# A change to a kernel

A Trainium2 kernel in raw Bass. Each change is traced through the code before it is run; then its result is given, and at the end why.

## The inputs

From the reference program:

~~~python
kernel_name = 'mk_adj_preln_d4_adj_r2_be23f4'
~~~

The reference program's inputs, by name, type and shape:

~~~text
x: float32 [16, 512, 384]
adj: bool [16, 512, 512]
L0_gnn_W: float32 [12, 384, 32]
L0_gnn_b: float32 [32]
L0_gnn_w_src: float32 [12, 32, 1]
L0_gnn_w_dst: float32 [12, 32, 1]
L0_gnn_H_w: float32 [384, 384]
L0_gnn_H_b: float32 [384]
L1_gnn_Wq: float32 [384, 384]
L1_gnn_bq: float32 [384]
L1_gnn_Wk: float32 [384, 384]
L1_gnn_bk: float32 [384]
L1_gnn_Wv: float32 [384, 384]
L1_gnn_bv: float32 [384]
L1_gnn_Wf: float32 [384, 384]
L1_gnn_bf: float32 [384]
L2_gnn_W: float32 [12, 384, 32]
L2_gnn_b: float32 [32]
L2_gnn_w_src: float32 [12, 32, 1]
L2_gnn_w_dst: float32 [12, 32, 1]
L2_gnn_H_w: float32 [384, 384]
L2_gnn_H_b: float32 [384]
L3_gnn_W: float32 [12, 384, 32]
L3_gnn_b: float32 [32]
L3_gnn_w_src: float32 [12, 32, 1]
L3_gnn_w_dst: float32 [12, 32, 1]
L3_gnn_H_w: float32 [384, 384]
L3_gnn_H_b: float32 [384]
~~~

## The kernel

This version passes the check below. Parts that the changes do not touch are left out, as marked.

~~~python
from contextlib import ExitStack
import concourse.bass as bass
from concourse import mybir
F32 = mybir.dt.float32
F32R = mybir.dt.float32r
BF16 = mybir.dt.bfloat16
U8 = mybir.dt.uint8
ALU = mybir.AluOpType
ACT = mybir.ActivationFunctionType
AX_X = mybir.AxisListType.X
P = 128
B = 16
N = 512
D = 384
NT = N // P
KC = D // P
H = 12
E = D // H
PAIRS = H // 2
MH = 6
MD = D // MH
EPS = 1e-5
NEG = -9000000000000000.0
Q0, Q1, Q2, Q3 = 0, 32, 64, 96
TASKS = 17
T_HNT, T_H = 0, 3
T_HT = (7, 9, 10)
T_Z = (8, 13, 14, 16)
T_D, T_S, T_COL = 11, 12, 15
SLOT_TASKS = ((0, 1, 2), (3, 4), (5, 6), (7, 8, 9, 10), (11, 12, 13), (14, 15, 16))
HC = P // E
ROWS = Q3
UNITS = MH * NT
MPAIRS = MH // 2
MTASKS = (("hT", 0), ("hT", 1), ("hT", 2), ("q", 0), ("v", 0), ("k", 0), ("v", 1), ("q", 1), ("v", 2),
          ("k", 1), ("v", 3), ("q", 2), ("k", 2))
MT = len(MTASKS)
SPLIT = tuple(n for n, (kind, c) in enumerate(MTASKS) if kind in "qk")
TASK_AT = {10: 0, 11: 1, 12: 2, 13: 3, 14: 4, 16: 5, 17: 6, 19: 7, 21: 8, 22: 9}
LATE_AT = {0: 10, 1: 11, 3: 12}
M_FIRST = 6
AT_STATS = 5
TURN = 3
AT_PV = 9 + TURN
OUT_AT = {6: 0, 7: 1, 8: 2, 10: 3}
CUT = 11
def program(nc, x, adj, adj_t, gat_w, gat_bias, gat_ws, wq, wk, wv, wf, mha_bias, mha_bf, out, passes=("g0", "m", "g2")):
    ctx = ExitStack()
    with ctx:
        def sb(name, shape, dt=F32):
            return ctx.enter_context(nc.sbuf_tensor(name, shape, dt))
        def sem(name):
            return ctx.enter_context(nc.semaphore(name))
        xin = sb("xin", [P, 2, NT, D])
        hn = sb("hn", [P, NT, D])
        hnT = sb("hnT", [P, KC, N])
        hn1 = sb("hn1", [P, NT, D])
        skip = sb("skip", [P, 2, NT, D])
        with nc.sbuf_tensor("gate", [P, 2, NT, D], F32) as gate:
            pass
        q_parts = sb("q_parts", [P, MH, N], F32R)
        with nc.sbuf_tensor("vals", [P, 2, NT, H, 64], F32) as vals:
            pass
        k_parts = sb("k_parts", [P, 2, MH, N], F32R)
        hb = sb("hb", [P, NT, D])
        thT = sb("thT", [P, KC, N])
        ucol = sb("ucol", [P, 2, NT, H])
        dcol = sb("dcol", [P, NT, H])
        wts = sb("wts", [P, 2, 2, NT, N])
        accT = sb("accT", [P, 2, N])
        rcp = sb("rcp", [P, NT, 2])
        o1 = sb("o1", [P, 2, NT, D])
        ex = sb("ex", [P, NT, D])
        res = sb("res", [P, NT, D])
        rows = sb("rows", [P, N])
        vrow = sb("vrow", [P, N])
        vparts = sb("vparts", [P, 2, N], F32R)
        maskb = sb("maskb", [P, 2, NT, N], U8)
        wcat = sb("wcat", [P, KC, 2 * D])
        wcol = sb("wcol", [P, KC, 2])
        wsd = sb("wsd", [P, KC, 2, 32])
        wts_row = wts[0:1, :, :, :, :].rearrange("p r a t n -> p (r a t n)")
        biasf = wts_row[:, 0:6 * D].rearrange("p (k d) -> p k d", k=3)
        biasp = wts_row[:, 6 * D:7 * D].bitcast(BF16).rearrange("p (k d) -> p k d", k=1)
        brow = sb("brow", [P, 2 * D], BF16)
        nb1 = sb("nb1", [P, 1])
        onesb = sb("onesb", [P, P], BF16)
        ident = sb("ident", [P, P])
# ... lines 89 to 114 left out
        banks = [ctx.enter_context(nc.psum_tensor(f"bank{i}", [P, 512], F32))[:, :] for i in range(8)]
# ... lines 116 to 141 left out
        task_done = sem("task_done")
        task_free = sem("task_free")
        dmax_done = sem("dmax_done")
        dmax_scaled = sem("dmax_scaled")
# ... lines 146 to 154 left out
        acc_done = sem("acc_done")
# ... lines 156 to 192 left out
        def nodes(ap):
            return ap.rearrange("(t p) d -> p t d", p=P)
        def met(eng):
            eng.sem_inc(waits_met[eng.engine], 1)
        def first_graphs_stored(eng, graphs, n):
            if not isinstance(graphs, int) or graphs > 0:
                eng.wait_ge(stored, (graphs - B + n) * 16 + 1)
        def walk(eng, gat, mha):
            n = 0
            if "g0" in passes:
                gat(0, 0, x, 0)
                n += B
            if "m" in passes:
                mha(out if n else x, n)
                n += B
            if "g2" in passes:
                with eng.Fori(0, 2) as l:
                    gat(l * B + B, l + 1, out, n - B)
# ... lines 211 to 226 left out
        def gat_slots(eng, base, pre, slot, drain):
# ... lines 228 to 230 left out
            with eng.Fori(0, B // 2 - 1) as j:
                for s in range(2):
                    i = base + j * 2 + s
                    for p in range(3, PAIRS):
                        slot(i, s, p, True, 2)
                    for p in range(3):
                        slot(i + 1, 1 - s, p, True, 2)
            for p in range(3, PAIRS):
                slot(base + B - 2, 0, p, True, 1)
            for p in range(PAIRS):
                slot(base + B - 1, 1, p, True, 0)
            drain(base + B - 1, 1)
# ... lines 243 to 245 left out
            def load_mask(s, src):
                sp.dma_start(maskb[:, s], src.rearrange("(t p) n -> p t n", p=P)).then_inc(mask_in[s], 16)
# ... lines 248 to 251 left out
                def turn(i, k, s, more):
                    if more:
                        sp.wait_ge(skip_ready, i + 1)
                        met(sp)
                        sp.dma_start(xin[:, s], nodes(src[k + 2])).then_inc(x_in[s], 16)
                        sp.wait_ge(wts_ready, i * H + H)
                        met(sp)
                        load_mask(s, adj_t[k + 2])
                    sp.wait_ge(res_ready, i + 2)
                    met(sp)
                    sp.dma_start(nodes(out[k]), res[:, :, :]).then_inc(stored, 16)
# ... lines 263 to 273 left out
                def turn(i, s, more):
                    if more:
                        sp.wait_ge(m_hn_ready, i + 1)
                        met(sp)
                        sp.dma_start(xin[:, s], nodes(src[i + 2])).then_inc(x_in[s], 16)
                        sp.wait_ge(m_negm_ready, i + 1)
                        met(sp)
                        load_mask(s, adj[i + 2])
                    sp.wait_ge(m_out_read, i * NT + NT + 1)
                    met(sp)
                    sp.dma_start(nodes(out[i]), res[:, :, :]).then_inc(stored, 16)
                def next_x(i):
                    sp.wait_ge(stored, (i + before) * 16 + 17)
                    met(sp)
                    sp.dma_start(res[:, :, :], nodes(src[i + 1])).then_inc(m_x_in, 16)
# ... lines 289 to 299 left out
        def _(pe):
# ... lines 301 to 304 left out
            def task(i, s, k):
                bank = ring[(s * TASKS + k) % 2]
                if not (isinstance(i, int) and i == 0 and k < 2):
                    pe.wait_ge(task_free, i * TASKS + k - 1)
                if k < T_H:
                    if k == 0:
                        pe.wait_ge(hn_ready, i + 1)
                    for t in range(NT):
                        last = nc.tensor.transpose(bank[:, t * P:(t + 1) * P], hn[:, t, k * P:(k + 1) * P], ident[:, :])
                elif k < T_HT[0] or k in T_Z:
                    is_h = k < T_HT[0]
                    t = k - T_H if is_h else T_Z.index(k)
                    cols = slice(0, D) if is_h else slice(D, 2 * D)
                    if k == T_H:
                        pe.wait_ge(task_free, i * TASKS + T_H)
                    nc.tensor.matmul(bank[:, 0:D], onesb[:, :], brow[:, cols], start=True, stop=False)
                    for c in range(KC):
                        last = nc.tensor.matmul(bank[:, 0:D], hnT[:, c, t * P:(t + 1) * P], wcat[:, c, cols],
                                                start=False, stop=c == KC - 1)
                elif k in T_HT:
                    c = T_HT.index(k)
                    if c == 0:
                        pe.wait_ge(task_free, i * TASKS + k)
                    for t in range(NT):
                        last = nc.tensor.transpose(bank[:, t * P:(t + 1) * P], hb[:, t, c * P:(c + 1) * P], ident[:, :])
                elif k in (T_D, T_S):
                    if k == T_D:
                        pe.wait_ge(task_free, i * TASKS + k)
                    for c in range(KC):
                        last = nc.tensor.matmul(bank[32 * c:32 * c + 32, :], wsd[:, c, int(k == T_D), :], thT[:, c, :],
                                                start=True, stop=True, tile_position=(0, 32 * c))
                else:
                    pe.wait_ge(task_free, i * TASKS + T_D + 1)
                    for t in range(NT):
                        last = nc.tensor.transpose(bank[:, t * P:(t + 1) * P], rows[:, t * P:(t + 1) * P], ident[:, :])
                last.then_inc(task_done, 1)
            def broadcast_v(i, s, a):
                if a == 0:
                    pe.wait_ge(vlo_ready, i + 1)
                if not (isinstance(i, int) and i == 0 and a < 4):
                    pe.wait_ge(wts_ready, i * H + a - 3)
                nc.tensor.matmul(vbc[a % 4][:, :], sel[:, a, :], vparts[:, s, :], start=True, stop=True).then_inc(vbc_done, 1)
            def weighted_sums(i, s, p):
                pe.wait_ge(vals_ready, i + 1)
                pe.wait_ge(wts_ready, i * H + 2 * p + 2)
                if not (isinstance(i, int) and i == 0 and p < 1):
                    pe.wait_ge(acc_free, i * PAIRS + p + 1)
                for t in range(NT):
                    for a in range(2):
                        last = nc.tensor.matmul(acc[64 * a:64 * a + 64, :], vals[:, s, t, 2 * p + a, :],
                                                wts[:, p % 2, a, t, :], start=t == 0, stop=t == NT - 1,
                                                tile_position=(0, 64 * a))
                last.then_inc(acc_done, 1)
            def turn_back(i, p):
                pe.wait_ge(acc_free, i * PAIRS + p + 2)
                if not (isinstance(i, int) and i == 0 and p < 1):
                    pe.wait_ge(o1_ready, i * PAIRS + p + 1)
                for t in range(NT):
                    last = nc.tensor.transpose(back[:, t * P:(t + 1) * P], accT[:, p % 2, t * P:(t + 1) * P], ident[:, :])
                last.then_inc(back_done, 1)
            def gat(base, layer, src, off):
                def pre(i, s):
                    for k in range(TASKS):
                        if k == T_H:
                            pe.wait_ge(w_in, 64 * (layer + 1))
                            pe.wait_ge(bias_done, layer + 1)
                        if k == T_D:
                            pe.wait_ge(wprep_pool, layer + 1)
                            pe.wait_ge(sel_ready, 1)
                        task(i, s, k)
                    broadcast_v(i, s, 0)
                    broadcast_v(i, s, 1)
                def slot(i, s, p, prev, nxt):
                    if p >= 1:
                        weighted_sums(i, s, p - 1)
                    elif prev:
                        weighted_sums(i - 1, 1 - s, PAIRS - 1)
                    if p < PAIRS - 1:
                        broadcast_v(i, s, 2 * p + 2)
                        broadcast_v(i, s, 2 * p + 3)
                    for n, k in enumerate(SLOT_TASKS[p]):
                        if nxt:
                            task(i + 1, 1 - s, k)
                        if n == 0 and p >= 1:
                            turn_back(i, p - 1)
                        elif n == 0 and prev:
                            turn_back(i - 1, PAIRS - 1)
                    if p == PAIRS - 1 and nxt:
                        broadcast_v(i + 1, 1 - s, 0)
                        broadcast_v(i + 1, 1 - s, 1)
                def drain(i, s):
                    weighted_sums(i, s, PAIRS - 1)
                    turn_back(i, PAIRS - 1)
                gat_slots(pe, base, pre, slot, drain)
            def mha(src, before):
                def mtask(i, s, n):
                    kind, c = MTASKS[n]
                    bank = mring[n % 2]
                    if not (isinstance(i, int) and i == 0 and n < 2):
                        pe.wait_ge(m_task_free, i * MT + (n - 1 if n >= 2 else 0))
                        if n < 2:
                            pe.wait_ge(m_split, i * len(SPLIT))
                        elif n - 2 in SPLIT:
                            pe.wait_ge(m_split, i * len(SPLIT) + SPLIT.index(n - 2) + 1)
                    if kind == "hT":
                        if c == 0:
                            pe.wait_ge(m_hn_ready, i + 1)
                        for t in range(NT):
                            last = nc.tensor.transpose(bank[:, t * P:(t + 1) * P], hn[:, t, c * P:(c + 1) * P], ident[:, :])
                    elif kind == "v":
                        for k in range(KC):
                            last = nc.tensor.matmul(bank[:, 0:D], hnT[:, k, c * P:(c + 1) * P], mwv[:, k, :],
                                                    start=k == 0, stop=k == KC - 1)
                    else:
                        w = mwq if kind == "q" else mwk
                        if n == SPLIT[0]:
                            pe.wait_ge(m_task_free, i * MT + KC)
                        for k in range(KC):
                            last = nc.tensor.matmul(bank[:, :], w[:, k, c * P:(c + 1) * P], hnT[:, k, :],
                                                    start=k == 0, stop=k == KC - 1)
                    last.then_inc(m_task_done, 1)
                def score(i, u):
                    h, t = u // NT, u % NT
                    if u % 8 == 0:
                        pe.wait_ge(m_split, i * len(SPLIT) + 2 * (h // 2) + 2)
                        pe.wait_ge(m_k_doubled, i * MPAIRS + h // 2 + 1)
                    if not (isinstance(i, int) and i == 0 and u < 2):
                        pe.wait_ge(m_masked, i * UNITS + u - 1)
                    for part in range(2):
                        last = nc.tensor.matmul(s_ps[u % 2][:, :], q_parts[:, h, t * P:(t + 1) * P], k_parts[:, part, h, :],
                                                start=part == 0, stop=part == 1)
                    last.then_inc(m_score_done, 1)
                def turn_probs(i, u):
                    pe.wait_ge(m_prob_ready, i * UNITS + u + 1)
                    if not (isinstance(i, int) and i == 0 and u < 2):
                        pe.wait_ge(m_probT_ready, i * UNITS + u - 1)
                    for k in range(NT):
                        last = nc.tensor.transpose(pt_ps[u % 2][:, k * P:(k + 1) * P], probs[:, u % 3, k * P:(k + 1) * P], ident[:, :])
                    last.then_inc(m_turned, 1)
                def context(i, s, q):
                    pe.wait_ge(m_probT_ready, i * UNITS + 8 * q + 8)
                    if q == 0:
                        pe.wait_ge(m_task_free, i * MT + MTASKS.index(("v", NT - 1)) + 1)
                    pe.wait_ge(m_ctx_ready, i * MPAIRS + q + 1)
                    for k in range(NT):
                        for a in range(2):
                            h = 2 * q + a
                            last = nc.tensor.matmul(ctx_ps[64 * a:64 * a + 64, :], mv_tile[:, s, k, h * MD:(h + 1) * MD],
                                                    probT[:, (s + q) % 2, a, k, :], start=k == 0, stop=k == NT - 1,
                                                    tile_position=(0, 64 * a))
                    last.then_inc(m_pv_done, 1)
                def project(i, t):
                    if t == 0:
                        pe.wait_ge(m_bias_done, 1)
                        pe.wait_ge(m_ctx_ready, i * MPAIRS + MPAIRS + 1)
                    pe.wait_ge(m_out_read, i * NT + t + 1)
                    nc.tensor.matmul(out_ps[:, 0:D], onesb[:, :], brow[:, 0:D], start=True, stop=False)
                    for c in range(KC):
                        last = nc.tensor.matmul(out_ps[:, 0:D], ctxT[:, c, t * P:(t + 1) * P], mwf[:, c, :],
                                                start=False, stop=c == KC - 1)
                    last.then_inc(m_out_done, 1)
                def pre(i, s):
                    for n in range(M_FIRST):
                        if n == SPLIT[0]:
                            pe.wait_ge(m_scaled, 1)
                        mtask(i, s, n)
                    score(i, 0)
                def at(i, s, u, prev, nxt):
                    if u < UNITS - 1:
                        score(i, u + 1)
                    elif nxt:
                        score(i + 1, 0)
                    if nxt and u in TASK_AT:
                        mtask(i + 1, 1 - s, TASK_AT[u])
                    if prev and u in LATE_AT:
# ... lines 480 to 492 left out
                def drain(i, s):
                    for u in range(UNITS - TURN, UNITS):
                        turn_probs(i, u)
                    context(i, s, 2)
                    for t in range(NT):
                        project(i, t)
# ... lines 499 to 501 left out
        def _(act):
            act.sem_inc(acc_free, 1)
            act.sem_inc(m_ctx_ready, 1)
            def load_first_graph(src, graphs, gat_graphs):
                if not isinstance(gat_graphs, int) or gat_graphs > 0:
                    act.wait_ge(skip_ready, gat_graphs)
                first_graphs_stored(act, graphs, 2)
                met(act)
                act.dma_start(xin[:, 0], nodes(src[0])).then_inc(x_in[0], 16)
            def load_second_graph(src):
                act.dma_start(xin[:, 1], nodes(src[1])).then_inc(x_in[1], 16)
            def normalize(i, s):
                act.wait_ge(nmr_ready, i + 1)
                act.wait_ge(hn_used, i) if not (isinstance(i, int) and i == 0) else None
                for t in range(NT):
                    last = nc.scalar.activation(hn[:, t, :], xin[:, s, t, :], ACT.Relu, bias=nmr[:, t:t + 1], scale=rstd[:, t:t + 1])
                last.then_inc(hn_ready, 1)
            def empty(i, s, k):
                bank = ring[(s * TASKS + k) % 2]
                act.wait_ge(task_done, i * TASKS + k + 1)
                if k < T_H:
                    last = nc.scalar.activation(hnT[:, k, :], bank[:, :], ACT.Copy)
                elif k < T_HT[0]:
                    if k == T_H and not (isinstance(i, int) and i == 0):
                        act.wait_ge(vals_ready, i)
                    last = nc.scalar.activation(hb[:, k - T_H, :], bank[:, 0:D], ACT.Copy)
                elif k in T_Z:
                    if k == T_Z[0] and not (isinstance(i, int) and i == 0):
                        act.wait_ge(res_ready, i)
                    last = nc.scalar.activation(gate[:, s, T_Z.index(k), :], bank[:, 0:D], ACT.Tanh, scale=0.5)
                elif k in T_HT:
                    last = nc.scalar.activation(thT[:, T_HT.index(k), :], bank[:, :], ACT.Tanh, bias=nb1[:, :])
                elif k == T_D:
                    act.wait_ge(dmax_ready, i + 1)
                    last = nc.scalar.activation(rows[0:ROWS, :], bank[0:ROWS, :], ACT.Exp, bias=dm[0:ROWS, 1:2],
                                                scale=slope[0:ROWS, 0:1])
                elif k == T_S:
                    last = nc.scalar.activation(vrow[0:ROWS, :], bank[0:ROWS, :], ACT.Relu, bias=dm[0:ROWS, 0:1])
                else:
                    by_head = bank.rearrange("p (t c r) -> p t c r", t=NT, c=4)
                    for tile, r in ((ucol[:, s, :, :], 0), (dcol[:, :, :], HC), (vals[:, s, :, :, E], HC)):
                        last = nc.scalar.activation(tile.rearrange("p t (c r) -> p t c r", c=KC),
                                                    by_head[:, :, 0:KC, r:r + HC], ACT.Copy)
                last.then_inc(task_free, 1)
                if k == T_S:
                    act.wait_ge(task_free, i * TASKS + T_S + 1)
                    nc.scalar.activation(vrow[0:ROWS, :], vrow[0:ROWS, :], ACT.Exp, scale=-0.8).then_inc(rows_ready, 1)
                    act.wait_ge(rows_ready, i + 1)
                    nc.scalar.activation(vparts[0:ROWS, s, :], vrow[0:ROWS, :], ACT.Copy).then_inc(vhi_ready, 1)
            def copy_acc(i, p):
                act.wait_ge(acc_done, i * PAIRS + p + 1)
                if not (isinstance(i, int) and i == 0 and p < 2):
                    act.wait_ge(back_done, i * PAIRS + p)
                nc.scalar.activation(accT[:, p % 2, :], acc[:, :], ACT.Copy).then_inc(acc_free, 1)
            def exps(i, s):
                act.wait_ge(o1_ready, i * PAIRS + PAIRS + 1)
                if not (isinstance(i, int) and i == 0):
                    act.wait_ge(res_ready, i + 1)
                nc.scalar.activation(ex[:, :, :], o1[:, s, :, :], ACT.Exp, bias=minus1[:, :]).then_inc(exp_done, 1)
            def gat(base, layer, src, off):
# ... lines 562 to 566 left out
                def pre(i, s):
                    if isinstance(i, int) and i == 0:
                        act.wait_ge(const_done, 1)
                        nc.scalar.activation(sel[:, :, :], selF, ACT.Copy).then_inc(sel_ready, 1)
                    normalize(i, s)
                    for k in range(TASKS):
                        if k == T_HT[0]:
                            act.wait_ge(bias_done, layer + 1)
                        if k == T_D:
                            normalize(i + 1, 1 - s)
                            act.wait_ge(vals_cleared, layer + 1)
                        empty(i, s, k)
                def slot(i, s, p, prev, nxt):
                    if p == 2 and prev:
                        exps(i - 1, 1 - s)
                    if p >= 1:
                        copy_acc(i, p - 1)
                    elif prev:
                        copy_acc(i - 1, PAIRS - 1)
                    if nxt:
                        for k in SLOT_TASKS[p]:
                            empty(i + 1, 1 - s, k)
                    if nxt == 2 and p == 5:
                        normalize(i + 2, s)
                def drain(i, s):
                    copy_acc(i, PAIRS - 1)
                    exps(i, s)
                gat_slots(act, base, pre, slot, drain)
            def mha(src, before):
# ... lines 596 to 602 left out
                def normalize(i, s, tiles=range(NT)):
                    act.wait_ge(m_nmr_ready, i + 1)
                    for t in tiles:
                        last = nc.scalar.activation(hn[:, t, :], xin[:, s, t, :], ACT.Relu, bias=nmr[:, t:t + 1], scale=rstd[:, t:t + 1])
                    if tiles[-1] == NT - 1:
                        last.then_inc(m_hn_ready, 1)
# ... lines 609 to 627 left out
                def double_low(i, n):
                    c = MTASKS[n][1]
                    act.wait_ge(m_split, i * len(SPLIT) + SPLIT.index(n) + 1)
                    for a in range(2):
                        own, other = slice(64 * a, 64 * a + 64), slice(64 * (1 - a), 64 * (1 - a) + 64)
                        last = nc.scalar.activation(k_parts[other, 1, 2 * c + a, :],
                                                    k_parts[own, 1, 2 * c + a, :].bitcast(F32), ACT.Copy)
                    last.then_inc(m_k_doubled, 1)
                def exp(i, u):
                    act.wait_ge(m_masked, i * UNITS + u + 1)
                    if not (isinstance(i, int) and i == 0 and u < 3):
                        act.wait_ge(m_prob_ready, i * UNITS + u - 2)
                    r = u % 3
                    nc.scalar.activation(expd[:, r, :], scores[:, r, :], ACT.Exp, bias=nmax[:, r:r + 1], scale=-1.0,
                                         accum_out=rsum[:, r:r + 1]).then_inc(m_exp_done, 1)
                def copy_ctx(i, q):
                    act.wait_ge(m_pv_done, i * MPAIRS + q + 2)
                    if q == 0:
                        act.wait_ge(m_out_done, i * NT + 1)
                    nc.scalar.activation(ctxT[:, q, :], ctx_ps[:, :], ACT.Identity, bias=mbias[:, 2, q:q + 1]).then_inc(m_ctx_ready, 1)
                def pre(i, s):
                    normalize(i, s)
                    for n in range(M_FIRST):
                        if n == SPLIT[0]:
                            act.wait_ge(m_scaled, 1)
                        empty(i, s, n)
                        if MTASKS[n][0] == "k":
                            double_low(i, n)
                def at(i, s, u, prev, nxt):
                    exp(i, u)
                    for due, n in tuple(TASK_AT.items()) + tuple(LATE_AT.items()):
                        if MTASKS[n][0] != "k" or (due + 3) % UNITS != u:
                            continue
                        if n in TASK_AT.values() and due + 3 < UNITS:
                            if nxt:
                                double_low(i + 1, n)
                        elif prev:
                            double_low(i, n)
                    if not prev and u >= 3 and M_FIRST + u - 3 < MT and MTASKS[M_FIRST + u - 3][0] == "k":
                        double_low(i, M_FIRST + u - 3)
                    if nxt and u == AT_STATS + 2:
                        normalize(i + 1, 1 - s, range(2))
                    if nxt and u == AT_STATS + 3:
                        normalize(i + 1, 1 - s, range(2, NT))
                    if nxt and u in TASK_AT:
                        empty(i + 1, 1 - s, TASK_AT[u])
                    if prev and u in LATE_AT:
# ... lines 675 to 684 left out
        def _(dve):
# ... lines 686 to 697 left out
                nc.vector.memset(slope[q:q + HC, :], 0.8)
                nc.vector.memset(low[q:q + 2 * HC, :], -1.0)
            for q in (Q0, Q1):
                nc.vector.memset(onesb[q:q + 1, :], 1.0)
            nc.vector.memset(onesb[Q2:Q2 + 1, :], 1.0).then_inc(const_step, 1)
            dve.wait_ge(const_step, 2)
            for q in (Q0, Q1, Q2):
                last = nc.vector.memset(low[q:q + HC, :], 0.0)
            last.then_inc(const_step, 1)
            def ln_stats(s, loads, n, stats_done, aggr_done, var_done):
                dve.wait_ge(x_in[s], loads)
                for t in range(NT):
                    last = nc.vector.bn_stats(st6[:, t, :], xin[:, s, t, :])
                last.then_inc(stats_done, 1)
                dve.wait_ge(stats_done, n)
                met(dve)
                for t in range(NT):
                    last = nc.vector.bn_aggr(mv[:, t, :], st6[:, t, :])
                last.then_inc(aggr_done, 1)
                dve.wait_ge(aggr_done, n)
                nc.vector.tensor_scalar(veps[:, :], mv[:, :, 1], EPS, None, ALU.add).then_inc(var_done, 1)
            def bias_rows(layer):
                n = [layer * 6]
                def link(ins):
                    n[0] = n[0] + 1
                    ins.then_inc(bias_step, 1)
                    dve.wait_ge(bias_step, n[0])
                dve.wait_ge(w_in, 64 * (layer + 1))
                nc.vector.tensor_scalar(nb1[:, :], nb1[:, :], -1.0, -1.0, ALU.mult, ALU.add)
                link(nc.vector.tensor_scalar(biasf[:, 0, 0:D], biasf[:, 0, 0:D], 1.0, None, ALU.add))
                link(nc.vector.tensor_copy(brow[0:1, :], biasf[:, 0, :]))
                link(nc.vector.tensor_tensor(biasf[:, 1, :], biasf[:, 0, :], brow[0:1, :], ALU.subtract))
                link(nc.vector.tensor_copy(biasp[:, 0, :], biasf[:, 1, :]))
                link(nc.vector.tensor_tensor(biasf[:, 2, :], biasf[:, 1, :], biasp[:, 0, :], ALU.subtract))
                link(nc.vector.tensor_copy(brow[Q1:Q1 + 1, :], biasp[:, 0, :]))
                nc.vector.tensor_copy(brow[Q2:Q2 + 1, :], biasf[:, 2, :]).then_inc(bias_done, 1)
            def neg_mean(i):
                dve.wait_ge(rstd_ready, i + 1)
                nc.vector.scalar_tensor_tensor(out=nmr[:, :], in0=mv[:, :, 0], scalar=-1.0, in1=rstd[:, :],
                                               op0=ALU.mult, op1=ALU.mult).then_inc(nmr_ready, 1)
            def dmax(i, s):
                d_bank = ring[(s * TASKS + T_D) % 2]
                dve.wait_ge(task_done, i * TASKS + T_D + 1)
                nc.vector.tensor_reduce(dm[0:ROWS, 0:1], d_bank[0:ROWS, :], AX_X, ALU.max).then_inc(dmax_done, 1)
                dve.wait_ge(dmax_done, i + 1)
                nc.vector.scalar_tensor_tensor(out=dm[0:ROWS, 1:2], in0=dm[0:ROWS, 0:1], scalar=-1.0, in1=slope[0:ROWS, :],
                                               op0=ALU.mult, op1=ALU.mult).then_inc(dmax_ready, 1)
            def v_low(i, s):
                dve.wait_ge(vhi_ready, i + 1)
                nc.vector.scalar_tensor_tensor(out=vparts[0:ROWS, s, :], in0=vparts[0:ROWS, s, :].bitcast(F32),
                                               scalar=low[0:ROWS, :], in1=vrow[0:ROWS, :],
                                               op0=ALU.mult, op1=ALU.add).then_inc(vlo_ready, 1)
            def values(i, s):
                dve.wait_ge(task_free, i * TASKS + T_COL + 1)
                nc.vector.tensor_tensor(vals[:, s, :, :, 0:E], hb[:, :, :].rearrange("p t (a e) -> p t a e", e=E),
                                        dcol[:, :, :].unsqueeze(3).to_broadcast([P, NT, H, E]),
                                        ALU.mult).then_inc(vals_ready, 1)
            def weights(i, s, a):
                dve.wait_ge(vbc_done, i * H + a + 1)
                if a % 2 == 0 and not (isinstance(i, int) and i == 0 and a < 4):
                    dve.wait_ge(acc_done, i * PAIRS + a // 2 - 1)
                for t in range(NT):
                    last = nc.vector.scalar_tensor_tensor(out=wts[:, a // 2 % 2, a % 2, t, :], in0=vbc[a % 4][:, :],
                                                          scalar=ucol[:, s, t, a:a + 1], in1=maskb[:, s, t, :],
                                                          op0=ALU.max, op1=ALU.mult)
                last.then_inc(wts_ready, 1)
            def divide(i, s, p):
                g = i * PAIRS + p + 1
                b4 = back.rearrange("p (t a c) -> p t a c", t=NT, a=2)
                dve.wait_ge(back_done, g + 1)
                nc.vector.reciprocal(rcp[:, :, :], b4[:, :, :, E]).then_inc(rcp_done, 1)
                dve.wait_ge(rcp_done, g)
                nc.vector.tensor_tensor(o1[:, s, :, 2 * p * E:(2 * p + 2) * E].rearrange("p t (a e) -> p t a e", e=E),
                                        b4[:, :, :, 0:E], rcp[:, :, :].unsqueeze(3).to_broadcast([P, NT, 2, E]),
                                        ALU.mult).then_inc(o1_ready, 1)
            def finish(i, s, off):
                dve.wait_ge(exp_done, i + 1)
                nc.vector.scalar_tensor_tensor(out=ex[:, :, :], in0=ex[:, :, :], scalar=1.0, in1=o1[:, s, :, :],
                                               op0=ALU.min, op1=ALU.max).then_inc(elu_done, 1)
                dve.wait_ge(elu_done, i + 1)
                dve.wait_ge(skip_ready, i + 1)
                nc.vector.tensor_tensor(ex[:, :, :], ex[:, :, :], gate[:, s, :, :], ALU.mult).then_inc(gated, 1)
                dve.wait_ge(gated, i + 1)
                dve.wait_ge(stored, (i + off) * 16 + 1)
                nc.vector.tensor_tensor(res[:, :, :], ex[:, :, :], skip[:, s, :, :], ALU.add).then_inc(res_ready, 1)
            def gat(base, layer, src, off):
                def nth(i, s):
                    return 8 * (i + off - s) + 16
                def pre(i, s):
                    stats(i, s)
                    neg_mean(i)
                    bias_rows(layer)
                    stats(i + 1, 1 - s)
                    neg_mean(i + 1)
                    dve.wait_ge(mask_in[s], nth(i, s))
                    dmax(i, s)
                    v_low(i, s)
                    values(i, s)
                def stats(i, s):
                    ln_stats(s, nth(i, s), i + 1, bn_stats_done, bn_aggr_done, var_ready)
                def slot(i, s, p, prev, nxt):
                    if p == 0 and prev:
                        dve.wait_ge(mask_in[s], nth(i, s))
                    weights(i, s, 2 * p)
                    if p >= 2:
                        divide(i, s, p - 2)
                    elif prev:
                        divide(i - 1, 1 - s, PAIRS + p - 2)
                    if p == 4 and nxt == 2:
                        stats(i + 2, s)
                    if p == 5 and nxt == 2:
                        neg_mean(i + 2)
                    if p == 5 and nxt:
                        v_low(i + 1, 1 - s)
                    weights(i, s, 2 * p + 1)
                    if p == 4 and nxt:
                        dmax(i + 1, 1 - s)
                    if p == 2 and prev:
                        finish(i - 1, 1 - s, off)
                    if p == 5 and nxt:
                        values(i + 1, 1 - s)
                def drain(i, s):
                    divide(i, s, PAIRS - 2)
                    divide(i, s, PAIRS - 1)
                    finish(i, s, off)
                gat_slots(dve, base, pre, slot, drain)
            def mha(src, before):
                def prepare_weights():
                    made = [0]
                    def link(ins):
                        made[0] += 1
                        ins.then_inc(m_bias_step, 1)
                        dve.wait_ge(m_bias_step, made[0])
                    dve.wait_ge(m_w_in, 16 * 5)
                    nc.vector.tensor_scalar(mwq, mwq, 0.125, None, ALU.mult)
                    nc.vector.tensor_scalar(mbias[:, 0, :], mbias[:, 0, :], 0.125, None, ALU.mult).then_inc(m_scaled, 1)
                    dve.wait_ge(m_bf_in, 16)
                    link(nc.vector.tensor_copy(brow[0:1, 0:D], biasf[:, 0, 0:D]))
                    link(nc.vector.tensor_tensor(biasf[:, 1, 0:D], biasf[:, 0, 0:D], brow[0:1, 0:D], ALU.subtract))
                    link(nc.vector.tensor_copy(biasp[:, 0, 0:D], biasf[:, 1, 0:D]))
                    link(nc.vector.tensor_tensor(biasf[:, 2, 0:D], biasf[:, 1, 0:D], biasp[:, 0, 0:D], ALU.subtract))
                    link(nc.vector.tensor_copy(brow[Q1:Q1 + 1, 0:D], biasp[:, 0, 0:D]))
                    nc.vector.tensor_copy(brow[Q2:Q2 + 1, 0:D], biasf[:, 2, 0:D]).then_inc(m_bias_done, 1)
                def stats(i, s):
                    ln_stats(s, 8 * (i + before - s) + 16, i + 1, m_stats_done, m_aggr_done, m_var_ready)
                def neg_mean(i):
                    dve.wait_ge(m_rstd_ready, i + 1)
                    nc.vector.scalar_tensor_tensor(out=nmr[:, :], in0=mv[:, :, 0], scalar=-1.0, in1=rstd[:, :],
                                                   op0=ALU.mult, op1=ALU.mult).then_inc(m_nmr_ready, 1)
                def split(i, n):
                    kind, c = MTASKS[n]
                    bank = mring[n % 2]
                    dve.wait_ge(m_task_free, i * MT + n + 1)
                    for a in range(2):
                        own, other = slice(64 * a, 64 * a + 64), slice(64 * (1 - a), 64 * (1 - a) + 64)
                        if kind == "q":
                            last = nc.vector.scalar_tensor_tensor(out=q_parts[other, 2 * c + a, :], in0=bank[own, :],
                                                                  scalar=mbias[own, 0, c:c + 1],
                                                                  in1=q_parts[own, 2 * c + a, :].bitcast(F32),
                                                                  op0=ALU.add, op1=ALU.subtract)
                        else:
                            last = nc.vector.scalar_tensor_tensor(out=k_parts[own, 1, 2 * c + a, :], in0=bank[own, :],
                                                                  scalar=mbias[own, 1, c:c + 1],
                                                                  in1=k_parts[own, 0, 2 * c + a, :].bitcast(F32),
                                                                  op0=ALU.add, op1=ALU.subtract)
                    last.then_inc(m_split, 1)
                def masked(i, s, u):
                    if u == 0:
                        dve.wait_ge(m_negm_ready, i + 1)
                    dve.wait_ge(m_score_done, i * UNITS + u + 1)
                    if not (isinstance(i, int) and i == 0 and u < 3):
                        dve.wait_ge(m_exp_done, i * UNITS + u - 2)
                    met(dve)
                    r = u % 3
                    nc.vector.tensor_tensor_reduce(out=scores[:, r, :], in0=s_ps[u % 2][:, :], in1=negm[:, s, u % NT, :],
                                                   scale=-1.0, scalar=3e38, op0=ALU.add, op1=ALU.min,
                                                   accum_out=nmax[:, r:r + 1]).then_inc(m_masked, 1)
                def invert(i, u):
                    dve.wait_ge(m_exp_done, i * UNITS + u + 1)
                    if not (isinstance(i, int) and i == 0 and u < 3):
                        dve.wait_ge(m_prob_ready, i * UNITS + u - 2)
                    nc.vector.reciprocal(rinv[:, u % 3:u % 3 + 1], rsum[:, u % 3:u % 3 + 1]).then_inc(m_rinv_ready, 1)
                def copy_probT(i, s, u):
                    h, t = u // NT, u % NT
                    q = h // 2
                    dve.wait_ge(m_turned, i * UNITS + u + 1)
                    if u % 8 == 0 and not (isinstance(i, int) and i == 0 and q < 2):
                        dve.wait_ge(m_pv_done, i * MPAIRS + q)
                    nc.vector.tensor_copy(probT[:, (s + q) % 2, h % 2, :, t * P:(t + 1) * P],
                                          pt_ps[u % 2].rearrange("p (k n) -> p k n", k=NT)).then_inc(m_probT_ready, 1)
                def residual(i, t):
                    dve.wait_ge(m_out_done, i * NT + t + 2)
                    if t == 0:
                        dve.wait_ge(m_x_in, i * 16 + 16)
                    nc.vector.tensor_tensor(res[:, t, :], out_ps[:, 0:D], res[:, t, :], ALU.add).then_inc(m_out_read, 1)
                def pre(i, s):
                    stats(i, s)
                    neg_mean(i)
                    prepare_weights()
                    for n in SPLIT:
                        if n < M_FIRST:
                            split(i, n)
                def at(i, s, u, prev, nxt):
                    masked(i, s, u)
                    if u >= 1:
# ... lines 903 to 909 left out
                    if prev and u in OUT_AT:
                        residual(i - 1, OUT_AT[u])
                    if nxt and TASK_AT.get(u - 2) in SPLIT:
                        split(i + 1, TASK_AT[u - 2])
                    if prev and TASK_AT.get(u - 2 + UNITS) in SPLIT:
# ... lines 915 to 917 left out
                    if not prev and M_FIRST + u - 2 in SPLIT and u >= 2:
                        split(i, M_FIRST + u - 2)
                    if nxt and u == AT_STATS:
                        stats(i + 1, 1 - s)
                    if nxt and u == AT_STATS + 1:
                        neg_mean(i + 1)
                def drain(i, s):
                    invert(i, UNITS - 1)
                    for u in range(UNITS - TURN - 1, UNITS):
                        copy_probT(i, s, u)
                    for t in range(NT):
                        residual(i, t)
                mha_units(dve, pre, at, drain)
            walk(dve, gat, mha)
        @block.gpsimd
        def _(pool):
            made = [0]
            def link(ins):
                made[0] += 1
                ins.then_inc(pool_const, 1)
                pool.wait_ge(pool_const, made[0])
            link(nc.gpsimd.memset(ident[:, :], 0.0))
            link(nc.gpsimd.memset(selF, 0.0))
            link(nc.gpsimd.memset(wsd[:, :, :], 0.0))
            link(nc.gpsimd.memset(mhalf[:, :], -0.5))
            link(nc.gpsimd.affine_select(out=ident[:, :], in_=ident[:, :], compare_op=ALU.not_equal, fill=1.0,
                                         base=0, pattern=[[-1, P]], channel_multiplier=1))
            for first in (0, HC):
                by_row = selF.rearrange("p (c r) n -> p c r n", c=KC)
                link(nc.gpsimd.affine_select(out=by_row, in_=by_row, compare_op=ALU.not_equal, fill=1.0, base=-first,
                                             pattern=[[-32, KC], [-1, HC], [0, P]], channel_multiplier=1))
            pool.wait_ge(const_step, 3)
            pool.sem_inc(const_done, 1)
            def rsqrt(i):
                pool.wait_ge(var_ready, i + 1)
                nc.gpsimd.tensor_tensor(rstd[:, :], veps[:, :], mhalf[:, :], ALU.pow).then_inc(rstd_ready, 1)
            def skip_early(i, s):
                pool.wait_ge(hn_ready, i + 1)
                if not (isinstance(i, int) and i == 0):
                    pool.wait_ge(res_ready, i)
                nc.gpsimd.tensor_tensor(skip[:, s, :, :], xin[:, s, :, :], hn[:, :, :], ALU.add).then_inc(xh_done, 1)
                if not (isinstance(i, int) and i == 0):
                    pool.wait_ge(skip_ready, i)
                    met(pool)
                nc.gpsimd.tensor_scalar(hn1[:, :, :], hn[:, :, :], 1.0, 1.0, ALU.add, ALU.mult).then_inc(hn_used, 1)
            def skip_late(i, s):
                pool.wait_ge(task_free, i * TASKS + T_Z[-1] + 1)
                pool.wait_ge(hn_used, i + 1)
                met(pool)
                nc.gpsimd.tensor_scalar(gate[:, s, :, :], gate[:, s, :, :], 0.5, 0.5, ALU.mult, ALU.add).then_inc(gate_half, 1)
                pool.wait_ge(gate_half, i + 1)
                nc.gpsimd.tensor_tensor(hn1[:, :, :], hn1[:, :, :], gate[:, s, :, :], ALU.mult).then_inc(gate_prod, 1)
                pool.wait_ge(gate_prod, i + 1)
                pool.wait_ge(xh_done, i + 1)
                nc.gpsimd.tensor_tensor(skip[:, s, :, :], skip[:, s, :, :], hn1[:, :, :], ALU.subtract).then_inc(skip_ready, 1)
            def gat(base, layer, src, off):
                def pre(i, s):
                    rsqrt(i)
                    pool.wait_ge(rstd_ready, i + 1)
                    pool.wait_ge(w_in, 64 * (layer + 1))
                    met(pool)
                    for j in range(HC):
                        own = slice(E * j, E * j + E)
                        for first in (0, HC):
                            last = nc.gpsimd.tensor_copy(wsd[own, :, :, first + j], wcol[own, :, :])
                    last.then_inc(wprep_pool, 1)
                    pool.wait_ge(wprep_pool, layer + 1)
                    pool.wait_ge(hn_ready, i + 1)
                    rsqrt(i + 1)
                    skip_early(i, s)
                    nc.gpsimd.memset(vals[:, :, :, :, :], 0.0).then_inc(vals_cleared, 1)
                def slot(i, s, p, prev, nxt):
                    if p == 4 and nxt == 2:
                        rsqrt(i + 2)
                    if p == 0:
                        skip_late(i, s)
                    if p == 1 and nxt:
                        skip_early(i + 1, 1 - s)
                gat_slots(pool, base, pre, slot, lambda i, s: None)
            def mha(src, before):
                def rsqrt(i):
                    pool.wait_ge(m_var_ready, i + 1)
                    nc.gpsimd.tensor_tensor(rstd[:, :], veps[:, :], mhalf[:, :], ALU.pow).then_inc(m_rstd_ready, 1)
                def mask(i, s):
                    pool.wait_ge(mask_in[s], 8 * (i + before - s) + 16)
                    met(pool)
                    nc.gpsimd.tensor_scalar(negm[:, s, :, :], maskb[:, s, :, :], -1.0, -NEG, ALU.add, ALU.mult).then_inc(m_negm_ready, 1)
                def scale(i, u):
                    r = u % 3
                    pool.wait_ge(m_rinv_ready, i * UNITS + u + 1)
                    if not (isinstance(i, int) and i == 0 and u < 3):
                        pool.wait_ge(m_turned, i * UNITS + u - 2)
                    met(pool)
                    nc.gpsimd.tensor_scalar(probs[:, r, :], expd[:, r, :], rinv[:, r:r + 1], 1.0, ALU.mult, ALU.mult).then_inc(m_prob_ready, 1)
                def pre(i, s):
                    rsqrt(i)
                    mask(i, s)
                def at(i, s, u, prev, nxt):
                    if u >= 1:
                        scale(i, u - 1)
                    elif prev:
                        scale(i - 1, UNITS - 1)
                    if nxt and u == AT_STATS:
                        rsqrt(i + 1)
                    if nxt and u == AT_PV + 1:
                        mask(i + 1, 1 - s)
                mha_units(pool, pre, at, lambda i, s: scale(i, UNITS - 1))
            walk(pool, gat, mha)
def layout(inputs):
    import numpy as np
    def a(name):
        return np.asarray(inputs[name])
    gat = ("L0_gnn_", "L2_gnn_", "L3_gnn_")
    adj = a("adj")
    return {
        "x": np.ascontiguousarray(a("x")),
        "adj": np.ascontiguousarray(adj),
        "adj_t": np.ascontiguousarray(adj.transpose(0, 2, 1)),
        "gat_w": np.stack([np.concatenate([a(g + "W").transpose(1, 0, 2).reshape(D, D), a(g + "H_w").T], 1) for g in gat]),
        "gat_bias": np.stack([np.concatenate([np.tile(a(g + "b"), H), a(g + "H_b")])[None] for g in gat]),
        "gat_ws": np.stack([np.stack([a(g + "w_src").reshape(D), a(g + "w_dst").reshape(D)], 1) for g in gat]),
        "wq": a("L1_gnn_Wq"), "wk": a("L1_gnn_Wk"), "wv": a("L1_gnn_Wv"), "wf": a("L1_gnn_Wf"),
        "mha_bias": np.ascontiguousarray(np.stack([a("L1_gnn_" + n) for n in ("bq", "bk", "bv")]).reshape(3, KC, P).transpose(2, 0, 1)),
        "mha_bf": a("L1_gnn_bf")[None],
    }
def kernel(**inputs):
    import numpy as np
    import concourse.bacc as bacc
    from concourse import mybir as mb
    from concourse.bass_utils import run_bass_kernel_spmd
    arrays = layout(inputs)
    nc = bacc.Bacc("TRN2", target_bir_lowering=False, num_devices=1)
    aps = [nc.dram_tensor(n, v.shape, mb.dt.from_np(v.dtype), kind="ExternalInput").ap() for n, v in arrays.items()]
    out = nc.dram_tensor("out", (B, N, D), mb.dt.float32, kind="ExternalOutput").ap()
    program(nc, *aps, out)
    r = run_bass_kernel_spmd(nc, [arrays], core_ids=[0])
    return np.asarray(r.results[0]["out"])
~~~

## The check

Each version is built for the chip and then run in the instruction-level simulator with its race detector on. The run must end, and the outputs must be finite and agree with the reference within bounds. A version can fail by a data race, a semaphore race, a deadlock, NaN or inf, wrong values, a read of memory that it has not written, or a refusal by the build. The simulator fills memory that was never written with NaN and refuses most reads of bytes that still belong to an earlier tile.

## Change 1, to the kernel above

~~~diff
--- before.py
+++ after.py
@@ -25,8 +25,8 @@
 TASKS = 17
 T_HNT, T_H = 0, 3
 T_HT = (7, 9, 10)
-T_Z = (8, 13, 14, 16)
-T_D, T_S, T_COL = 11, 12, 15
+T_Z = (8, 12, 15, 16)
+T_D, T_S, T_COL = 11, 13, 14
 SLOT_TASKS = ((0, 1, 2), (3, 4), (5, 6), (7, 8, 9, 10), (11, 12, 13), (14, 15, 16))
 HC = P // E
 ROWS = Q3
@@ -385,13 +385,13 @@
                     for n, k in enumerate(SLOT_TASKS[p]):
                         if nxt:
                             task(i + 1, 1 - s, k)
+                        if n == 0 and p == PAIRS - 1 and nxt:
+                            broadcast_v(i + 1, 1 - s, 0)
+                            broadcast_v(i + 1, 1 - s, 1)
                         if n == 0 and p >= 1:
                             turn_back(i, p - 1)
                         elif n == 0 and prev:
                             turn_back(i - 1, PAIRS - 1)
-                    if p == PAIRS - 1 and nxt:
-                        broadcast_v(i + 1, 1 - s, 0)
-                        broadcast_v(i + 1, 1 - s, 1)
                 def drain(i, s):
                     weighted_sums(i, s, PAIRS - 1)
                     turn_back(i, PAIRS - 1)
@@ -754,6 +754,8 @@
                                         ALU.mult).then_inc(vals_ready, 1)
             def weights(i, s, a):
                 dve.wait_ge(vbc_done, i * H + a + 1)
+                if a == 0:
+                    dve.wait_ge(task_free, i * TASKS + T_COL + 1)
                 if a % 2 == 0 and not (isinstance(i, int) and i == 0 and a < 4):
                     dve.wait_ge(acc_done, i * PAIRS + a // 2 - 1)
                 for t in range(NT):
@@ -799,13 +801,15 @@
                     if p == 0 and prev:
                         dve.wait_ge(mask_in[s], nth(i, s))
                     weights(i, s, 2 * p)
+                    if p == 0 and prev:
+                        values(i, s)
                     if p >= 2:
                         divide(i, s, p - 2)
                     elif prev:
                         divide(i - 1, 1 - s, PAIRS + p - 2)
+                    if p == 3 and nxt == 2:
+                        stats(i + 2, s)
                     if p == 4 and nxt == 2:
-                        stats(i + 2, s)
-                    if p == 5 and nxt == 2:
                         neg_mean(i + 2)
                     if p == 5 and nxt:
                         v_low(i + 1, 1 - s)
@@ -814,8 +818,6 @@
                         dmax(i + 1, 1 - s)
                     if p == 2 and prev:
                         finish(i - 1, 1 - s, off)
-                    if p == 5 and nxt:
-                        values(i + 1, 1 - s)
                 def drain(i, s):
                     divide(i, s, PAIRS - 2)
                     divide(i, s, PAIRS - 1)
@@ -987,7 +989,7 @@
                     skip_early(i, s)
                     nc.gpsimd.memset(vals[:, :, :, :, :], 0.0).then_inc(vals_cleared, 1)
                 def slot(i, s, p, prev, nxt):
-                    if p == 4 and nxt == 2:
+                    if p == 3 and nxt == 2:
                         rsqrt(i + 2)
                     if p == 0:
                         skip_late(i, s)
~~~

### Trace

1. Hunks in order.
   - Constants: `T_Z = (8, 12, 15, 16)`, `T_D, T_S, T_COL = 11, 13, 14`. `SLOT_TASKS` is unchanged, so slot 4 runs D, Z1, S and slot 5 runs COL, Z2, Z3. This touches the ring banks, `task_done`, `task_free`, `gate`, `rows`, `vrow`, `ucol`, `dcol`.
   - PE `slot`: the two `broadcast_v(i + 1, ...)` move from the end of slot 5 to after its first task (`vbc[0]`, `vbc[1]`, `vbc_done`).
   - DVE `weights`: for a == 0, a new wait on `task_free`.
   - DVE `slot`: `values` moves from slot 5 of the previous graph to slot 0 of its own; `stats(i + 2)` moves from slot 4 to 3, `neg_mean(i + 2)` from 5 to 4.
   - Pool `slot`: `rsqrt(i + 2)` moves from slot 4 to 3.

2. Are the task numbers still a permutation? 0-2 HNT, 3-6 H, 7/9/10 HT, 8/12/15/16 Z, 11 D, 13 S, 14 COL: all 17, each once. `TASKS` stays odd, so `(s * TASKS + k) % 2` still alternates across graphs. Task k waits for `task_free` >= 17i + k - 1, so tasks up to k - 2 have been emptied, and its bank is free.

3. Data for the renumbered PE tasks. Task 11 waits for 17i + 11, so task 10's `thT` is written. Task 13 reads the same `thT` and needs nothing newer. Task 14 waits for 17i + 13 and also for `T_D + 1` = 12, so `rows` from the Exp of task 11 is complete. Z1 at 12 reads `hnT`, `wcat` and `brow`, settled since the H tasks. The next graph's `hnT` write waits for a later `task_done`, behind Z3.

4. ACT side of the renumbering. `empty` 11 waits for `dmax_ready`, 13 uses `dm` after that. Could the next `dmax` overwrite `dm` before task 13 reads it? It waits for the next graph's task 11 to be done, which PE issues only after old tasks have been emptied, 13 included. `vrow` of graph i+1 is rewritten at 13, after ACT passed `dmax_ready` for i+1, which DVE produces after `v_low(i)`. No overlap. `T_Z[0]` and `T_Z[-1]` remain 8 and 16, so the `res_ready` wait and Pool's `skip_late` threshold of 17 keep their meaning.

5. Early broadcast, question: can PE wait in slot 5 on something that needs PE's later work? `broadcast_v(i+1, 0)` needs `vlo_ready` i + 2 and `wts_ready` 12i + 9; a == 1 needs 12i + 10. Weights 8 and 9 are in DVE's slot 4. `v_low(i+1)` comes in DVE's slot 5 after `weights(i, 10)`, `divide(i, 3)`.
   - `weights(i, 10)` needs vbc 10 (PE slot 4) and `acc_done` 6i + 4, from `weighted_sums(i, 3)` in PE slot 4.
   - `divide(i, 3)` needs `turn_back(i, 3)`, PE slot 4.
   - `v_low` needs `vhi_ready` from task 13, PE slot 4; its ACT emptying follows `dmax(i+1)`, DVE slot 4.
   All lie ahead of the broadcast on PE, so the new position forms no cycle. `turn_back(i, 4)` after it is needed only by `divide(i, 4)` in the next slot 0.

6. `vbc[0]` and `vbc[1]` last held a = 8 and a = 9, whose reads are covered by those same `wts_ready` counts. `vparts[:, 1 - s]` is the half that `v_low(i+1)` has just completed, ordered by `vlo_ready`.

7. `values(i)` in slot 0: who else writes its inputs? `hb` is rewritten by `empty(i+1, 3)` in ACT's slot 1, behind `act.wait_ge(vals_ready, i)`, which with its argument i+1 demands that graph i's values are done. `dcol` is single; `empty(i+1, 14)` comes later on ACT than that wait. The late read is closed for both.

8. Does that wait lock ACT? ACT in slot 1 first runs `copy_acc(i, 0)`, then waits for `vals_ready`. DVE reaches `values(i)` after `weights(i, 0)`, which needs vbc 0 (issued in the prior slot 5), task 14's emptying (ACT's prior slot 5), the mask, and `acc_done` 6i - 1, meaning `weighted_sums(i-1, 4)` of the prior slot 5. All earlier. PE's `weighted_sums(i, 0)` in slot 1 waits for `vals_ready` i + 1 and for weight 1, both from DVE slot 0; `divide(i-1, 4)` between them needs `turn_back(i-1, 4)` of the prior slot 5.

9. `values(i)` overwrites the `vals` half last read by `weighted_sums(i-2, ...)`; the `acc_done` wait in `weights(i, 0)` already covers all of graph i-2. Column E comes from ACT's task 14 and does not overlap `0:E`.

10. `ucol` lost its implied order when `values` moved behind `weights(i, 0)`. The new line `dve.wait_ge(task_free, i * TASKS + T_COL + 1)` asks for 17i + 15, the emptying of task 14, so the read is ordered. ACT alone increments `task_free` there, and its queue is strict FIFO by the Trainium skill's PSUM page, so the count identifies the task.

11. First and last graphs. A graph whose slot 0 has `prev` false is the base graph; `pre` still calls `values`. The opening lines of `gat_slots` are left out, but the printed ones give `prev` True to every other graph, including `base + B - 1`, so each graph gets one `values` call. `nxt` is the same in slots 3, 4 and 5 of a graph, so `stats`, `rsqrt`, `neg_mean` and `normalize` stay matched.

12. Earlier statistics: `mv`, `veps`, `rstd`, `nmr` are single. `stats(i+2)` writes `mv` and `veps` after `neg_mean(i+1)`, which waited for `rstd_ready` and so for Pool's read of `veps`. `rsqrt(i+2)` follows `skip_early(i+1)`, which waited for `hn_ready` i + 2, so `normalize(i+1)` has finished with `rstd` and `nmr`. `neg_mean(i+2)` waits for `rstd_ready` and inherits that order.

13. Deadlock over the earlier `stats`? It needs `x_in[s]`; SP loads it after `skip_ready` i + 1 and after the previous turn's `res_ready` i + 1, from `finish(i-1)` in DVE slot 2. Pool's `skip_early(i+1)` needs the same `res_ready`. Slot 3 on DVE lies after slot 2, so the chain runs forward. `neg_mean` in slot 4 precedes `weights(i, 9)`, yet its Pool input depends on nothing later than `stats`.

14. Forecast: no fault was found; every moved access has an ordering line. The riskiest new access is the late read of `dcol` and `hb` by `values`, closed by `act.wait_ge(vals_ready, i)` at `T_H`; next is `ucol` in `weights`, closed by the added `task_free` wait. The version should pass.

Verdict before the run: it passes the check (chance of passing: 88 in 100).

### Result

The version passed the check.

## Why change 1 passed

A near version failed with a data race:

~~~text
RaceCondition: Single-core race (core 0)
READ(ucol) without proper synchronization with prior op WRITE(ucol) which is Activation instruction #58, but this READ is only synchronized with Activation instructions through #57.
Prior Instruction I-4359 : ACT Activation wait:S[task_done]>=R[Activation_tmp_4356] out=[dt.float32@ucol_set+48:[[96, 128], [1, 48]]] in=[dt.float32@bank6_set:[[512, 128], [128, 4], [32, 3], [1, 4]], 0, 1, 0] func=ActivationFunctionType.Copy 
[cut]
~~~

From that version to this one:

~~~diff
--- before.py
+++ after.py
@@ -26,6 +26,6 @@
 T_HNT, T_H = 0, 3
 T_HT = (7, 9, 10)
-T_Z = (8, 12, 14, 16)
-T_D, T_S, T_COL = 11, 13, 15
+T_Z = (8, 12, 15, 16)
+T_D, T_S, T_COL = 11, 13, 14
 SLOT_TASKS = ((0, 1, 2), (3, 4), (5, 6), (7, 8, 9, 10), (11, 12, 13), (14, 15, 16))
 HC = P // E
@@ -386,11 +386,11 @@
                         if nxt:
                             task(i + 1, 1 - s, k)
+                        if n == 0 and p == PAIRS - 1 and nxt:
+                            broadcast_v(i + 1, 1 - s, 0)
+                            broadcast_v(i + 1, 1 - s, 1)
                         if n == 0 and p >= 1:
                             turn_back(i, p - 1)
                         elif n == 0 and prev:
                             turn_back(i - 1, PAIRS - 1)
-                    if p == PAIRS - 1 and nxt:
-                        broadcast_v(i + 1, 1 - s, 0)
-                        broadcast_v(i + 1, 1 - s, 1)
                 def drain(i, s):
                     weighted_sums(i, s, PAIRS - 1)
@@ -755,4 +755,6 @@
             def weights(i, s, a):
                 dve.wait_ge(vbc_done, i * H + a + 1)
+                if a == 0:
+                    dve.wait_ge(task_free, i * TASKS + T_COL + 1)
                 if a % 2 == 0 and not (isinstance(i, int) and i == 0 and a < 4):
                     dve.wait_ge(acc_done, i * PAIRS + a // 2 - 1)
~~~

The easiest break is `ucol`. With `values` behind `weights(i, 0)`, its `task_free` wait no longer precedes that read on DVE.

In the near version `T_COL` was 15 and `weights` had no such wait. Its broadcasts followed task 16, which waits for 17i+15, so through `vbc_done` DVE inherited tasks 0 to 14 only, not COL. The message fits: the unsynchronized write is `ucol_set+48`, the set s = 1, one Activation instruction beyond #57. The reader is likely `weights(1, 0)`, since the message names only the read of `ucol`.

Here COL is 14, but the broadcasts follow task 14, whose ring wait reaches 17i+13. Even `vlo_ready` brings in ACT's work only through the two activations that follow task 13's emptying. Neither covers COL. The added `dve.wait_ge(task_free, i * TASKS + T_COL + 1)` asks for 17i+15, the increment on COL's last activation, and ACT's queue is strict FIFO by the Trainium skill's PSUM page.

In the kernel before the change, `values(i + 1, 1 - s)` in slot 5 made that wait on DVE before the next `weights`. The late reads of `hb` and `dcol` are held by `act.wait_ge(vals_ready, i)` at `T_H`. The deciding rule comes from the code's counts and the message. The simulator's pass does not settle the chip.

The trace in hindsight. Step 10 decided it: it saw that `ucol` lost its implied order and counted the new wait as 17i + 15. Step 7 closed `hb` and `dcol` correctly.

Step 5 has a false clause: `turn_back(i, 4)` is "needed only by `divide(i, 4)`". `copy_acc(i+1, 0)` also waits, with `back_done` 6i + 6. Because `divide` waits g + 1, that is the count of `turn_back(i, 4)`. That wait is in ACT's next slot 1, so no cycle follows.

Step 11 rested partly on the left-out opening of `gat_slots`, as it said. The pass settles, for the simulator, the doubts about deadlock in steps 5, 8 and 13.

To carry over. When a consumer with a semaphore wait is moved later on its engine, check which earlier reads on that engine relied on its wait, and count what the remaining cross-engine chain really covers.
